# A change to a kernel

A Trainium2 kernel in raw Bass. Each change is traced through the code before it is run; then its result is given, and at the end why.

## The inputs

From the reference program:

~~~python
kernel_name = 'mk_vit_tower_d1_tok_img768_r4_f9647e'
~~~

The reference program's inputs, by name, type and shape:

~~~text
x: float32 [16, 3, 96, 96]
L0_tok_conv_w: float32 [192, 3, 16, 16]
L0_tok_conv_b: float32 [192]
L0_tok_pos_table: float32 [1024, 192]
L0_attn_norm1_w: float32 [192]
L0_attn_in_proj_W: float32 [192, 1025]
L0_attn_conv_w: float32 [640, 4]
L0_attn_conv_b: float32 [640]
L0_attn_dt_bias: float32 [1]
L0_attn_A_log: float32 [1]
L0_attn_D: float32 [1]
L0_attn_ssm_norm_w: float32 [384]
L0_attn_out_proj_W: float32 [384, 192]
L0_attn_norm2_w: float32 [192]
L0_attn_mlp_W1: float32 [192, 768]
L0_attn_mlp_W2: float32 [768, 192]
L0_ffn_Wg: float32 [192, 8]
L0_ffn_W1: float32 [8, 192, 384]
L0_ffn_b1: float32 [8, 384]
L0_ffn_W2: float32 [8, 384, 192]
L0_ffn_b2: float32 [8, 192]
~~~

## The kernel

This version passes the check below. Parts that the changes do not touch are left out, as marked.

~~~python
from contextlib import ExitStack
import concourse.bass as bass
from concourse import mybir
ALU = mybir.AluOpType
ACT = mybir.ActivationFunctionType
F32 = mybir.dt.float32
F32R = mybir.dt.float32r
U32 = mybir.dt.uint32
P = 128
IMAGES, LENGTH = 16, 36
T = IMAGES * LENGTH
D = 192
REST = D - P
PATCH_CHUNKS = 768 // P
INNER = 384
IC = INNER // P
STATE = 128
TAPS = 4
PROJ = 2 * INNER + 2 * STATE + 1
FF = 768
FC = FF // P
# ... lines 22 to 24 left out
EPS = 1e-5
TILES = [(k * P, min(P, T - k * P)) for k in range((T + P - 1) // P)]
NT = len(TILES)
HALF_TILES = [range(0, 2), range(2, NT)]
HALVES = [(0, 2 * P), (2 * P, T - 2 * P)]
PER = 3
GROUP = PER * LENGTH
GROUPS = [(g * GROUP, min(GROUP, T - g * GROUP)) for g in range((T + GROUP - 1) // GROUP)]
NG = len(GROUPS)
FULL = T // GROUP
LAST = T - FULL * GROUP
B_, C_, X0 = 0, 1, 2
CONV_SRC = [3, 4, 0, 1, 2]
PROJ_COL = [INNER + P * s for s in CONV_SRC] + [P * j for j in range(IC)]
NQ = len(CONV_SRC)
ITEMS = [(0, 0), (1, 0), (2, 0), (3, 0), (0, 1), (1, 1), (2, 1), (3, 1)] + \
# ... lines 41 to 48 left out
V_DTB = V_SSM + IC
# ... lines 50 to 57 left out
def build(nc, patches, posbias, vectors, in_proj, out_proj, mlp1, mlp2, first, second, b2, out):
    with ExitStack() as ctx:
        def sb(name, shape, dt=F32):
            return ctx.enter_context(nc.sbuf_tensor(name, shape, dt))
        def sem(name):
            return ctx.enter_context(nc.semaphore(name))
        bank = [ctx.enter_context(nc.psum_tensor(f"bank{i}", [P, 512], F32)) for i in range(8)]
        TILE_BANK = bank[0:5]
        WORK = bank[5:8]
        TURN = [(bank[0][:, 0:256], bank[1][0:REST, 0:256]), (bank[2][:, 0:320], bank[3][0:REST, 0:320])]
        PROJ_RING = [bank[5], bank[6], bank[7], bank[1]]
# ... lines 69 to 75 stand in the diff
            return first_bank[0:m, n * GROUP:n * GROUP + m] if n < 4 else \
                second_bank[0:m, (n - 4) * GROUP:(n - 4) * GROUP + m]
        pt = sb("pt", [P, PATCH_CHUNKS, T + D])
        pos = sb("pos", [P, NT + 1, D])
        vec = sb("vec", [P, V_ALL])
        w_in = sb("w_in", [P, 2, PROJ])
        w_out = sb("w_out", [P, IC, D])
        w_m1 = sb("w_m1", [P, 2, FF])
        w_m2 = sb("w_m2", [P, FC, D])
# ... lines 85 to 87 left out
        in_h = sb("in_h", [P, 2, PROJ], F32R)
        in_l = sb("in_l", [P, 2, PROJ], F32R)
        out_h = sb("out_h", [P, IC, D], F32R)
        out_l = sb("out_l", [P, IC, D], F32R)
        m1_h = sb("m1_h", [P, 2, FF], F32R)
        m1_l = sb("m1_l", [P, 2, FF], F32R)
        m2 = sb("m2", [P, FC, 2, D], F32R)
# ... lines 95 to 100 left out
        ident = sb("ident", [P, P])
        upto = sb("upto", [GROUP, GROUP])
        after = sb("after", [GROUP, GROUP])
# ... lines 104 to 107 left out
        h0 = sb("h0", [P, NT, D])
        xln = sb("xln", [P, NT, D])
        rows = sb("rows", [P, NT, D])
        res = sb("res", [P, NT, D])
# ... lines 112 to 116 left out
        ss3 = sb("ss3", [P, NT])
        ss4 = sb("ss4", [P, NT])
# ... lines 119 to 124 left out
        conv = hid[:, 0:NQ, :]
# ... lines 126 to 138 left out
        dt_ln = sb("dt_ln", [GROUP, NG])
        dt_pos = sb("dt_pos", [GROUP, NG])
        dt = sb("dt", [GROUP, NG])
        exp_a = sb("exp_a", [GROUP, 1])
        da = sb("da", [GROUP, NG])
        da_after, decay, mix = (
            t[0:GROUP, :, :].rearrange("p k n -> p (k n)")[:, 0:NG * GROUP].rearrange("p (g n) -> p g n", g=NG)
            for t in (rows, res, acc))
        xt = xraw[0:GROUP, :, :].rearrange("p q t -> p (q t)")[:, 0:NG * INNER].rearrange(
            "p (g c) -> p g c", g=NG)
        scoreT = rows[0:EXPERTS, :, :].rearrange("e k n -> e (k n)")[:, 0:T]
        cwT = res[0:EXPERTS, :, :].rearrange("e k n -> e (k n)")[:, 0:T]
# ... lines 151 to 155 left out
        top_f = sb("top_f", [P, NT, 2])
        gap = sb("gap", [P, NT])
        th = sb("th", [P, NT])
        prob = sb("prob", [P, NT, 2])
        chosen = sb("chosen", [P, NT, 2, EXPERTS])
# ... lines 161 to 167 stand in the diff
        ld_cb2, ld_cb3, ld_cb, st_gate = sem("ld_cb2"), sem("ld_cb3"), sem("ld_cb"), sem("st_gate")
        stored = sem("stored")
        pool_own, act_own, dve_own = sem("pool_own"), sem("act_own"), sem("dve_own")
        consts, skip_ready, zeroed = sem("consts"), sem("skip_ready"), sem("zeroed")
# ... lines 172 to 174 left out
        m2_hi, m2_lo = sem("m2_hi"), sem("m2_lo")
# ... lines 176 to 178 left out
        tok_done, h0_done = sem("tok_done"), sem("h0_done")
        base_ready, power_done = sem("base_ready"), sem("power_done")
        xln_done, rows_done = sem("xln_done"), sem("rows_done")
        turned, turned_hi, turned_lo = sem("turned"), sem("turned_hi"), sem("turned_lo")
# ... lines 183 to 189 stand in the diff
        g_done, mix_raw, mix_done = sem("g_done"), sem("mix_raw"), sem("mix_done")
        xt_done, xt_even, xt_odd = sem("xt_done"), sem("xt_even"), sem("xt_odd")
        y_done, yz_done, yz_hi, yz_lo = sem("y_done"), sem("yz_done"), sem("yz_hi"), sem("yz_lo")
        yz_sq, yz_sum = sem("yz_sq"), sem("yz_sum")
        ss3_sum, ss3_most, ss3_base = sem("ss3_sum"), sem("ss3_most"), sem("ss3_base")
        out_done, res_done, ss4_done = sem("out_done"), sem("res_done"), sem("ss4_done")
# ... lines 196 to 207 left out
        UPS = 2 * HC
        LAG = 2
        PERIODS = EXPERTS - 2
        def w1_at(e):
# ... lines 212 to 220 stand in the diff
        @block.sync
        def _(sp):
            for c in range(PATCH_CHUNKS):
                sp.dma_start(pt[:, c, :], patches[c]).then_inc(ld_patch[c], 16)
                if c == 1:
# ... lines 226 to 233 stand in the diff
            sp.dma_start(w_m1[:, :, :], mlp1).then_inc(ld_m1, 16)
            sp.dma_start(w_m2[:, :, :], mlp2).then_inc(ld_m2, 16)
            for e in range(2):
                sp.dma_start(w_e1[e][:, :], first[e]).then_inc(ld_e1[e], 16)
                sp.dma_start(w_e2[e][:, :, :], second[e]).then_inc(ld_e2[e], 16)
            sp.wait_ge(up_used, MLP_UPS + UPS + HC)
            sp.dma_start(w_e1[0][:, :], first[2]).then_inc(ld_e1[0], 16)
            sp.wait_ge(cwT_copy, 2)
            sp.dma_start(gate_rows[:, :], cwT).then_inc(st_gate, 16)
            sp.wait_ge(st_gate, 16)
            def gate_weights(e, landed):
                sp.dma_start(cb[:, e * T:(e + 1) * T], gate_rows[e:e + 1, :].broadcast_to([P, T]))\
                    .then_inc(landed, 16)
            gate_weights(2, ld_cb2)
            sp.wait_ge(ex_lo, w2_at(0))
            sp.dma_start(w_e2[0][:, :, :], second[2]).then_inc(ld_e2[0], 16)
            sp.wait_ge(up_used, MLP_UPS + 2 * UPS)
            sp.dma_start(w_e1[1][:, :], first[3]).then_inc(ld_e1[1], 16)
            gate_weights(3, ld_cb3)
            sp.wait_ge(ex_lo, w2_at(1))
            sp.dma_start(w_e2[1][:, :, :], second[3]).then_inc(ld_e2[1], 16)
            for e in range(4, EXPERTS):
                gate_weights(e, ld_cb)
            with sp.Fori(0, PERIODS // 2 - 1) as i:
                for s in range(2):
                    sp.wait_ge(up_used, i * (2 * UPS) + (MLP_UPS + (s + 3) * UPS))
                    sp.dma_start(w_e1[s][:, :], first[bass.ds(i * 2 + (s + 4), 1), :, :].rearrange(
                        "a p n -> (a p) n")).then_inc(ld_e1[s], 16)
                    sp.wait_ge(ex_lo, i * 4 + (2 * s + 7))
# ... lines 263 to 265 left out
            for k, (t0, m) in enumerate(TILES):
                sp.wait_ge(sum_done, k + 1)
                sp.dma_start(out[t0:t0 + m, :], acc[0:m, k, :]).then_inc(stored, 16)
            sp.wait_ge(stored, 16 * NT)
        @block.gpsimd
        def _(pool):
            own = [0]
            def link(ins):
                own[0] += 1
                ins.then_inc(pool_own, 1)
                pool.wait_ge(pool_own, own[0])
            g = nc.gpsimd
            def power(t, a, b):
                g.tensor_tensor(t[:, a:b], t[:, a:b], minus_half[:, 0:b - a], ALU.pow).then_inc(power_done, 1)
            link(g.memset(ident[:, :], 0.0))
            g.affine_select(out=ident[:, :], in_=ident[:, :], compare_op=ALU.not_equal, fill=1.0, base=0,
                            pattern=[[-1, P]], channel_multiplier=1).then_inc(consts, 1)
            g.memset(ones[:, :], 1.0).then_inc(consts, 1)
            g.memset(minus_half[:, :], -0.5).then_inc(consts, 1)
            for m, low, high in ((upto, (0, 0), (0, 1)), (after, (-1, -1), (LENGTH - 1, 0))):
                v = m[:, :].rearrange("r (j c) -> r j c", j=PER)
                link(g.memset(m[:, :], 1.0))
                link(g.affine_select(out=v, in_=v, compare_op=ALU.is_ge, fill=0.0, base=low[0],
                                     pattern=[[-LENGTH, PER], [low[1], LENGTH]], channel_multiplier=1))
                g.affine_select(out=v, in_=v, compare_op=ALU.is_ge, fill=0.0, base=high[0],
                                pattern=[[LENGTH, PER], [high[1], LENGTH]],
                                channel_multiplier=-1).then_inc(consts, 1)
            g.iota(column[:, :], pattern=[[1, EXPERTS]], base=0, channel_multiplier=0,
                   allow_small_or_imprecise_dtypes=True).then_inc(consts, 1)
            g.memset(cs[:, :].bitcast(F32), 0.0).then_inc(zeroed, 1)
            g.memset(b2s[:, :, :].bitcast(F32), 0.0).then_inc(b2_zeroed, 1)
            pool.wait_ge(ld_vec, 16)
            pool.wait_ge(consts, 6)
            g.tensor_scalar(skip[:, :], ident[0:GROUP, 0:GROUP], vec[0:GROUP, V_D:V_D + 1], 0.0, ALU.mult,
                            ALU.add).then_inc(skip_ready, 1)
            for n, tiles in enumerate(HALF_TILES):
# ... lines 302 to 308 stand in the diff
                g.tensor_scalar(b2s[row:row + EXPERTS, 0, :], b2_sb[row:row + EXPERTS, :], 1.0, 0.0, ALU.mult,
                                ALU.add).then_inc(b2_hi, 1)
            pool.wait_ge(b2_hi, 2)
            g.tensor_tensor(b2s[0:EXPERTS, 1, :], b2_sb[0:EXPERTS, :], b2s[0:EXPERTS, 0, :].bitcast(F32),
                            ALU.subtract).then_inc(b2_ready, 1)
            pool.wait_ge(ld_m1, 16)
            for j, col in enumerate((V_N2A, V_N2C)):
                n2 = vec[:, col:col + 1]
                g.tensor_scalar(m1_h[:, j, :], w_m1[:, j, :], n2, 0.0, ALU.mult, ALU.add).then_inc(m1_hi, 1)
                pool.wait_ge(m1_hi, j + 1)
                link(g.tensor_scalar(w_m1[:, j, :], w_m1[:, j, :], n2, 0.0, ALU.mult, ALU.add))
# ... lines 320 to 326 stand in the diff
            g.tensor_tensor(decay[:, 0:FULL, :], decay[:, 0:FULL, :],
                            upto[:, :].rearrange("r (a c) -> r a c", a=1).broadcast_to([GROUP, FULL, GROUP]),
                            ALU.mult).then_inc(decay_done, 1)
            g.tensor_tensor(decay[0:LAST, FULL, 0:LAST], decay[0:LAST, FULL, 0:LAST], upto[0:LAST, 0:LAST],
                            ALU.mult).then_inc(decay_done, 1)
            for n, (t0, m) in enumerate(GROUPS):
# ... lines 333 to 358 stand in the diff
                                e1_h[s][:, :, :].rearrange("p a n -> p (a n)").bitcast(F32),
                                ALU.subtract).then_inc(ex_lo, 1)
            def low2(s, count):
                pool.wait_ge(ex_hi, count)
                g.tensor_tensor(e2[s][:, :, 1, :], w_e2[s][:, :, :], e2[s][:, :, 0, :].bitcast(F32),
                                ALU.subtract).then_inc(ex_lo, 1)
# ... lines 365 to 367 left out
            for n, tiles in enumerate(HALF_TILES):
                pool.wait_ge(base_ready, 3 + n)
                power(rstd, tiles.start, tiles.stop)
# ... lines 371 to 374 left out
            g.tensor_scalar(cs[0:EXPERTS, :], cwT, 1.0, 0.0, ALU.mult, ALU.add).then_inc(cwT_hi, 1)
            pool.wait_ge(cwT_hi, 1)
            g.tensor_tensor(cs[32:SPREAD, :], cwT, cs[0:EXPERTS, :].bitcast(F32), ALU.subtract)\
# ... lines 378 to 387 left out
        def _(act):
            a = nc.scalar
            own = [0]
            def link(ins):
                own[0] += 1
                ins.then_inc(act_own, 1)
                act.wait_ge(act_own, own[0])
            a.preload_act_table_set("natural_log_exp_and_others")
            act.wait_ge(ld_vec, 16)
            a.activation(exp_a[:, :], vec[0:GROUP, V_ALOG:V_ALOG + 1], ACT.Exp).then_inc(a_ready, 1)
            act.wait_ge(ld_in, 16)
            for j, v in enumerate((V_N1A, V_N1C)):
                a.activation(in_h[:, j, :], w_in[:, j, :], ACT.Copy, scale=vec[:, v:v + 1]).then_inc(in_hi, 1)
            act.wait_ge(ld_out, 16)
            for c in range(IC):
                a.activation(out_h[:, c, :], w_out[:, c, :], ACT.Copy,
                             scale=vec[:, V_SSM + c:V_SSM + c + 1]).then_inc(out_hi, 1)
            def turn_high(n):
                t0, m = HALVES[n % 2]
                srcA, srcB = TURN[n % 2]
                act.wait_ge(turned, n + 1)
                a.copy(xa_h[:, t0:t0 + m], srcA).then_inc(turned_hi, 1)
                a.copy(xc[0:REST, t0:t0 + m], srcB).then_inc(turned_hi, 1)
# ... lines 411 to 417 stand in the diff
                    return
                w = V_CONVW + CONV_SRC[q] * TAPS + TAPS - 1
                b = V_CONVB + CONV_SRC[q]
                a.copy(xraw[:, q, t0:t0 + m], src)
                a.activation(conv[:, q, t0:t0 + m], src, ACT.Identity, scale=vec[:, w:w + 1],
                             bias=vec[:, b:b + 1]).then_inc(proj_used, 1)
            turn_high(0)
            take_item(0)
            take_item(1)
            turn_high(1)
            for n in range(2, 6):
                take_item(n)
            act.wait_ge(dtr_done, 1)
            for (t0, m), src in zip(HALVES, DT_ROW):
                a.copy(dt_row[:, t0:t0 + m], src).then_inc(dtr_read, 1)
            take_item(6)
            take_item(7)
            act.wait_ge(dt_in, 1)
            link(a.activation(dt_abs[:, :], dtv[:, :], ACT.Abs))
            link(a.activation(dt_exp[:, :], dt_abs[:, :], ACT.Exp, scale=-1.0))
            a.activation(dt_ln[:, :], dt_exp[:, :], ACT.Ln, bias=1.0).then_inc(dt_soft, 1)
# ... lines 439 to 449 stand in the diff
                act.wait_ge(conv_done, q + 1)
# ... lines 451 to 473 stand in the diff
                    act.wait_ge(ss4_done, k)
                a.activation(squares[0:m, :], res[0:m, k, :], ACT.Square, accum_out=ss4[0:m, k:k + 1])\
                    .then_inc(ss4_done, 1)
                if k == NT - 2:
# ... lines 478 to 483 left out
            def high1(s, loads):
                act.wait_ge(ld_e1[s], loads)
                a.copy(e1_h[s][:, :, :].rearrange("p a n -> p (a n)"), w_e1[s][:, 0:EXPERT_W1])\
                    .then_inc(ex_hi, 1)
            def high2(s, loads):
                act.wait_ge(ld_e2[s], loads)
                a.copy(e2[s][:, :, 0, :], w_e2[s][:, :, :]).then_inc(ex_hi, 1)
# ... lines 491 to 503 left out
            def expert_high(s, j, before):
# ... lines 505 to 510 left out
                a.copy(hid_h[:, s * HC + c, t0:t0 + m], hid[:, s * HC + c, t0:t0 + m]).then_inc(hid_hi, 1)
# ... lines 512 to 518 left out
            for (t0, m), bk in zip(HALVES, (bank[1], bank[4])):
                a.copy(scoreT[:, t0:t0 + m], bk[0:EXPERTS, 0:m]).then_inc(gate_read, 1)
# ... lines 521 to 531 left out
            for t0, t1, bk in GATE_T:
                a.copy(cwT[:, t0:t1], bk[0:EXPERTS, 0:t1 - t0]).then_inc(cwT_copy, 1)
# ... lines 534 to 556 left out
        def _(dve):
# ... lines 558 to 562 left out
            def link(ins):
                step(ins)
                dve.wait_ge(dve_own, own[0])
            for small in (mv, rstd, ustd, ss3, ss4, dtv, gs):
                step(v.memset(small[:], 1.0))
            dve.wait_ge(ld_vec, 16)
            wg = vec[:, V_WGA:V_ALL].rearrange("p (a e) -> p a e", a=2)
            link(v.tensor_copy(wg_h[:, :, :], wg))
            v.tensor_tensor(wg_l[:, :, :], wg, wg_h[:, :, :].bitcast(F32), ALU.subtract).then_inc(wg_ready, 1)
            for j, (w, r) in enumerate(((V_N1A, P), (V_N1C, REST))):
# ... lines 573 to 585 stand in the diff
                dve.wait_ge(h0_done, k + 1)
                link(v.bn_stats(stats[0:m, k, :], h0[0:m, k, :]))
                ins = v.bn_aggr(mv[0:m, k, :], stats[0:m, k, :])
                (link if last else step)(ins)
            def embed_base(tiles):
                a, b = tiles.start, tiles.stop
                v.tensor_scalar(ustd[:, a:b], mv[:, a:b, 1], 1.0 + EPS, EPS * EPS, ALU.mult, ALU.add)\
                    .then_inc(base_ready, 1)
            def embed_rows(n):
                dve.wait_ge(power_done, POW_U + n + 1)
                for k in HALF_TILES[n]:
                    m = TILES[k][1]
                    v.tensor_scalar(rows[0:m, k, :], h0[0:m, k, :], mv[0:m, k, 0:1], ustd[0:m, k:k + 1],
                                    ALU.subtract, ALU.mult).then_inc(rows_done, 1)
            def turn_low(n):
# ... lines 601 to 603 left out
                v.tensor_tensor(xa_l[:, t0:t0 + m], srcA, xa_h[:, t0:t0 + m].bitcast(F32), ALU.subtract)\
                    .then_inc(turned_lo, 1)
                dve.wait_ge(turned_hi, 2 * n + 2)
                v.tensor_tensor(xc[REST:P, t0:t0 + m], srcB, xc[0:REST, t0:t0 + m].bitcast(F32),
                                ALU.subtract).then_inc(turned_lo, 1)
            embed(0)
            embed(1)
# ... lines 611 to 616 stand in the diff
            embed(3)
            embed(4)
            for k in (3, 4):
                m = TILES[k][1]
                dve.wait_ge(h0_done, k + 1)
                step(v.bn_stats(stats[0:m, k, :], h0[0:m, k, :]))
            turn_low(0)
            dve.wait_ge(dve_own, own[0])
            for k in (3, 4):
                m = TILES[k][1]
                step(v.bn_aggr(mv[0:m, k, :], stats[0:m, k, :]))
            dve.wait_ge(dve_own, own[0])
            link(v.tensor_scalar(rstd[:, :], mv[:, :, 1], EPS, None, ALU.add))
            embed_base(HALF_TILES[1])
            embed_rows(1)
            dve.wait_ge(power_done, POW_X + 1)
            for k, (t0, m) in enumerate(TILES[0:2]):
                v.tensor_scalar(xln[0:m, k, :], h0[0:m, k, :], mv[0:m, k, 0:1], rstd[0:m, k:k + 1],
                                ALU.subtract, ALU.mult).then_inc(xln_done, 1)
            turn_low(1)
            for k in range(2, NT):
                m = TILES[k][1]
                v.tensor_scalar(xln[0:m, k, :], h0[0:m, k, :], mv[0:m, k, 0:1], rstd[0:m, k:k + 1],
                                ALU.subtract, ALU.mult).then_inc(xln_done, 1)
            for c in range(IC):
                dve.wait_ge(out_hi, c + 1)
                v.scalar_tensor_tensor(out_l[:, c, :], w_out[:, c, :], vec[:, V_SSM + c:V_SSM + c + 1],
                                       out_h[:, c, :].bitcast(F32), ALU.mult, ALU.subtract).then_inc(out_lo, 1)
            def tap(qs, items, k):
                for n, (q, item) in enumerate(zip(qs, items)):
# ... lines 647 to 649 left out
                    if k == 1:
                        dve.wait_ge(proj_used, item)
                    else:
                        dve.wait_ge(tapped, tap_count[q])
                    ins = v.scalar_tensor_tensor(cv[:, :, k:], xv[:, :, 0:LENGTH - k], vec[:, w:w + 1],
                                                 cv[:, :, k:], ALU.mult, ALU.add)
# ... lines 656 to 662 left out
            tap((B_, C_), (5, 6), 1)
            tap((B_, C_), (5, 6), 2)
            dve.wait_ge(dtc_done, 1)
            link(v.tensor_scalar(dtv[:, 0:FULL], DT_COL[0:GROUP, 0:FULL], vec[0:GROUP, V_DTB:V_DTB + 1], None,
                                 ALU.add))
            v.tensor_scalar(dtv[0:LAST, FULL:NG], DT_COL[0:LAST, FULL:NG], vec[0:LAST, V_DTB:V_DTB + 1], None,
                            ALU.add).then_inc(dt_in, 1)
            tap((B_, C_), (5, 6), 3)
            dve.wait_ge(dt_in, 1)
            link(v.tensor_scalar(dt_pos[:, :], dtv[:, :], 0.0, None, ALU.max))
            dve.wait_ge(dt_soft, 1)
# ... lines 674 to 679 stand in the diff
                tap((X0 + 2,), (10,), k)
# ... lines 681 to 692 stand in the diff
                    dve.wait_ge(y_done, n + 1)
                    src = work(n)[:, 0:IC * m].rearrange("p (c t) -> p c t", c=IC)
                    v.tensor_tensor(yz[:, :, t0:t0 + m], src, zs[:, :, t0:t0 + m], ALU.mult)\
                        .then_inc(yz_done, 1)
                if 1 <= n <= NG:
                    t0, m = GROUPS[n - 1]
# ... lines 699 to 729 stand in the diff
            turn_low(2)
            residual(4)
            mlp_rows(1)
            def split_hidden(n):
                h, c = divmod(n, FC)
                t0, m = HALVES[h]
                dve.wait_ge(up_used, n + 1)
                link(v.tensor_copy(hid_h[:, c, t0:t0 + m], hid[:, c, t0:t0 + m]))
                v.tensor_tensor(hid_l[:, c, t0:t0 + m], hid[:, c, t0:t0 + m],
                                hid_h[:, c, t0:t0 + m].bitcast(F32), ALU.subtract).then_inc(hid_split, 1)
# ... lines 740 to 743 left out
            def second_residual(k):
                m = TILES[k][1]
                dve.wait_ge(mlp_done, k + 1)
                v.tensor_tensor(acc[0:m, k, :], TILE_BANK[k][0:m, 0:D], h0[0:m, k, :], ALU.add)\
                    .then_inc(h1_half, 1)
                dve.wait_ge(h1_half, k + 1)
                v.tensor_tensor(acc[0:m, k, :], TILE_BANK[k][0:m, D:2 * D], acc[0:m, k, :], ALU.add)\
# ... lines 751 to 754 left out
            def second_base(tiles):
                a, b = tiles.start, tiles.stop
                v.tensor_scalar(rstd[:, a:b], mv[:, a:b, 1], EPS, None, ALU.add).then_inc(base_ready, 1)
            def expert_rows(n):
                dve.wait_ge(power_done, POW_2 + n + 1)
                for k in HALF_TILES[n]:
                    m = TILES[k][1]
                    v.tensor_scalar(rows[0:m, k, :], acc[0:m, k, :], mv[0:m, k, 0:1], rstd[0:m, k:k + 1],
                                    ALU.subtract, ALU.mult).then_inc(rows_done, 1)
# ... lines 764 to 774 left out
            def weigh(e, s, j, before):
# ... lines 776 to 784 left out
                v.tensor_tensor(hid[:, s * HC + c, t0:t0 + m], hid[:, s * HC + c, t0:t0 + m], weight,
                                ALU.mult).then_inc(scaled, 1)
# ... lines 787 to 805 left out
            v.tensor_tensor(gap[:, :], top[:, :, 0], top[:, :, 1], ALU.subtract).then_inc(gap_done, 1)
# ... lines 807 to 814 left out
            dve.wait_ge(consts, 6)
# ... lines 816 to 825 left out
            v.tensor_tensor(cw[:, :, :], share[:, :, 0, :], share[:, :, 1, :], ALU.add).then_inc(cw_done, 1)
# ... lines 827 to 831 left out
            def combine(k):
# ... lines 833 to 835 left out
                v.scalar_tensor_tensor(acc[0:m, k, :], TILE_BANK[k][0:m, 0:D], cw[0:m, k, 0:1],
                                       acc[0:m, k, :], ALU.mult, ALU.add).then_inc(y0_half, 1)
            def combine_rest(k):
                m = TILES[k][1]
                dve.wait_ge(y0_half, k + 1)
                v.scalar_tensor_tensor(acc[0:m, k, :], TILE_BANK[k][0:m, D:2 * D], cw[0:m, k, 0:1],
                                       acc[0:m, k, :], ALU.mult, ALU.add).then_inc(y0_used, 1)
# ... lines 843 to 880 left out
        def _(pe):
            mm = nc.tensor.matmul
            turn_to = nc.tensor.transpose
            for c in range(PATCH_CHUNKS):
                pe.wait_ge(ld_patch[c], 16)
                for k, (t0, m) in enumerate(TILES):
                    ins = mm(TILE_BANK[k][0:m, 0:D], pt[:, c, t0:t0 + m], pt[:, c, T:T + D],
                             start=(c == 0), stop=(c == PATCH_CHUNKS - 1))
                    if c == PATCH_CHUNKS - 1:
                        ins.then_inc(tok_done, 1)
            def turn(n):
                at0, width = HALVES[n % 2]
                toA, toB = TURN[n % 2]
                for k in HALF_TILES[n % 2]:
                    t0, m = TILES[k]
                    at = t0 - at0
                    pe.wait_ge(rows_done, NT * (n // 2) + k + 1)
                    turn_to(toA[:, at:at + m], rows[0:m, k, 0:P], ident[0:m, 0:m])
                    ins = turn_to(toB[:, at:at + m], rows[0:m, k, P:D], ident[0:m, 0:m])
                ins.then_inc(turned, 1)
            def product192(dst, w_h, w_l, c0, n, t0, m):
                wah, wch = w_h[:, 0, c0:c0 + n], w_h[:, 1, c0:c0 + n]
                wal, wcl = w_l[:, 0, c0:c0 + n], w_l[0:REST, 1, c0:c0 + n]
                mm(dst, wah, xa_h[:, t0:t0 + m], start=True, stop=False)
                mm(dst, wah, xa_l[:, t0:t0 + m], start=False, stop=False)
                mm(dst, wal, xa_h[:, t0:t0 + m], start=False, stop=False)
                mm(dst, wch, xc[:, t0:t0 + m], start=False, stop=False)
                return mm(dst, wcl, xc[0:REST, t0:t0 + m], start=False, stop=True)
# ... lines 909 to 917 stand in the diff
            pe.wait_ge(turned_lo, 2)
            item(0)
            item(1)
            turn(1)
            item(2)
            item(3)
            pe.wait_ge(turned_lo, 4)
            item(4)
            item(5)
            for (t0, m), dst in zip(HALVES, DT_ROW):
                ins = product192(dst, in_h, in_l, PROJ - 1, 1, t0, m)
            ins.then_inc(dtr_done, 1)
            item(6)
            item(7)
            pe.wait_ge(dtr_read, 2)
            for n, (t0, m) in enumerate(GROUPS):
                ins = mm(DT_COL[0:m, n:n + 1], dt_row[:, t0:t0 + m], ones[0:1, :], start=True, stop=True)
            ins.then_inc(dtc_done, 1)
            item(8)
            item(9)
# ... lines 938 to 969 stand in the diff
                for c in range(IC):
                    ins = mm(work(n)[:, c * m:(c + 1) * m], xt[0:m, n, c * P:(c + 1) * P],
                             mix[0:m, n, 0:m], start=True, stop=True)
                ins.then_inc(y_done, 1)
            def square_sums(n):
                pe.wait_ge(yz_done, n + 4)
                for at, k in enumerate(HALF_TILES[n]):
                    t0, m = TILES[k]
                    pe.wait_ge(yz_sum, covering(k))
                    ins = mm(SUMS[n][0:m, at:at + 1], yz2[:, 0, t0:t0 + m], ones[:, :], start=True, stop=True)
                ins.then_inc(ss3_sum, 1)
            def output(k):
                t0, m = TILES[k]
                pe.wait_ge(yz_lo, covering(k))
                dst = TILE_BANK[k][0:m, 0:D]
                for c in range(IC):
                    mm(dst, yz_h[:, c, t0:t0 + m], out_h[:, c, :], start=(c == 0), stop=False)
# ... lines 987 to 995 stand in the diff
            pe.wait_ge(out_lo, IC)
            output(0)
            mixed(4)
            output(1)
            square_sums(0)
            mixed(5)
# ... lines 1002 to 1009 stand in the diff
                for c in range(chunks):
                    pair = w[:, c, :, :].rearrange("p a n -> p (a n)")
                    mm(both, hid_h[:, chunk0 + c, t0:t0 + m], pair, start=start and c == 0, stop=False)
                    ins = mm(high, hid_l[:, chunk0 + c, t0:t0 + m], w[:, c, 0, :], start=False,
# ... lines 1014 to 1017 left out
            for n in range(MLP_UPS):
# ... lines 1019 to 1026 left out
                product192(work(n)[:, 0:m], m1_h, m1_l, c * P, P, t0, m).then_inc(up_done, 1)
            pe.wait_ge(m2_lo, 1)
            for k in range(NT):
                if k == NT - 1:
                    turn(4)
                pe.wait_ge(hid_split, FC if k in HALF_TILES[0] else 2 * FC)
                down(k, m2, FC, 0, True, True).then_inc(mlp_done, 1)
# ... lines 1034 to 1036 left out
            def up(s, j, before):
# ... lines 1038 to 1040 left out
                product192(work(j)[:, 0:m], e1_h[s], e1_l[s], c * P, P, t0, m).then_inc(up_done, 1)
# ... lines 1042 to 1051 left out
            gate(1, bank[4]).then_inc(gate_done, 1)
# ... lines 1053 to 1105 left out
def _position_ids():
    import numpy as np
    side, n = 32, 6
    boundaries = np.arange(1.0 / side, 1.0, 1.0 / side, dtype=np.float32)
    frac = np.arange(0.0, 1.0 - 1e-06, 1.0 / n, dtype=np.float32)
    at = np.searchsorted(boundaries, frac, side="right")
    return (at[:, None] * side + at).reshape(-1)
def kernel(**inputs):
    import numpy as np
    import concourse.bacc as bacc
    from concourse.bass_utils import run_bass_kernel_spmd
    x = {n: np.asarray(a) for n, a in inputs.items()}
    def spread(v):
        return np.broadcast_to(np.reshape(v, (1, -1)), (P, np.size(v)))
    def twice(w):
        rest = w[P:D]
        return np.stack([w[0:P], np.concatenate([rest, rest])], axis=1)
    def chunked(w):
        return np.reshape(w, (-1, P, w.shape[1])).transpose(1, 0, 2)
    patches = x["x"].reshape(IMAGES, 3, 6, 16, 6, 16).transpose(1, 3, 5, 0, 2, 4)
    patches = patches.reshape(PATCH_CHUNKS, P, T)
# ... lines 1127 to 1133 stand in the diff
        np.reshape(x["L0_attn_conv_b"], (NQ, P)).T,
        twice(x["L0_attn_norm1_w"][:, None])[:, :, 0],
        twice(x["L0_attn_norm2_w"][:, None])[:, :, 0],
        np.reshape(x["L0_attn_ssm_norm_w"], (IC, P)).T,
        spread(x["L0_attn_dt_bias"]), spread(x["L0_attn_A_log"]), spread(x["L0_attn_D"]),
        twice(x["L0_ffn_Wg"]).reshape(P, 2 * EXPERTS)], axis=1)
    first = np.stack([np.concatenate([
        twice(x["L0_ffn_W1"][e]).reshape(P, EXPERT_W1),
        np.reshape(x["L0_ffn_b1"][e], (HC, P)).T], axis=1) for e in range(EXPERTS)])
    arrays = {
        "patches": np.concatenate([patches, tok_w], axis=2),
        "posbias": posbias,
        "vectors": vectors,
        "in_proj": twice(x["L0_attn_in_proj_W"]),
        "out_proj": chunked(x["L0_attn_out_proj_W"]),
        "mlp1": twice(x["L0_attn_mlp_W1"]),
        "mlp2": chunked(x["L0_attn_mlp_W2"]).reshape(P, FC * D),
        "first": first,
        "second": np.stack([chunked(w).reshape(P, EXPERT_W2) for w in x["L0_ffn_W2"]]),
# ... lines 1153 to 1163 left out
~~~

## The check

Each version is built for the chip and then run in the instruction-level simulator with its race detector on. The run must end, and the outputs must be finite and agree with the reference within bounds. A version can fail by a data race, a semaphore race, a deadlock, NaN or inf, wrong values, a read of memory that it has not written, or a refusal by the build. The simulator fills memory that was never written with NaN and refuses most reads of bytes that still belong to an earlier tile.

## Change 1, to the kernel above

~~~diff
--- before.py
+++ after.py
@@ -69,7 +69,10 @@
         DT_ROW = [bank[4][0:1, 0:256], bank[0][0:1, 0:320]]
         DT_COL = bank[2]
         SUMS = [bank[5], bank[6]]
-        XT = [bank[0], bank[3]]
+        SEG = [bank[4], bank[2]]
+        G = [bank[3], bank[0]]
+        LAST_ITEMS = [bank[4], bank[2]]
+        XT = [bank[1], bank[3], bank[0], bank[7]]
         WEIGHT1 = [bank[5], bank[6]]
         GATE_T = [(0, 512, bank[3]), (512, T, bank[4])]
         def scan_pair(n, m, first_bank, second_bank):
@@ -161,7 +164,8 @@
         share = sb("share", [P, NT, 2, EXPERTS])
         cw = sb("cw", [P, NT, EXPERTS])
         ld_patch = [sem(f"ld_patch{c}") for c in range(PATCH_CHUNKS)]
-        ld_pos, ld_vec, ld_in, ld_out = sem("ld_pos"), sem("ld_vec"), sem("ld_in"), sem("ld_out")
+        ld_pos, ld_pos_rest = sem("ld_pos"), sem("ld_pos_rest")
+        ld_vec, ld_in, ld_out = sem("ld_vec"), sem("ld_in"), sem("ld_out")
         ld_m1, ld_m2, ld_b2 = sem("ld_m1"), sem("ld_m2"), sem("ld_b2")
         ld_e1 = [sem("ld_e10"), sem("ld_e11")]
         ld_e2 = [sem("ld_e20"), sem("ld_e21")]
@@ -183,7 +187,7 @@
         proj_done, proj_used = sem("proj_done"), sem("proj_used")
         dtr_done, dtr_read, dtc_done, dt_in, dt_soft = (sem("dtr_done"), sem("dtr_read"), sem("dtc_done"),
                                                         sem("dt_in"), sem("dt_soft"))
-        a_ready, da_in, da_ready = sem("a_ready"), sem("da_in"), sem("da_ready")
+        a_ready, da_in, da_ready, da_rest = sem("a_ready"), sem("da_in"), sem("da_ready"), sem("da_rest")
         seg_done, exp_done, decay_done = sem("seg_done"), sem("exp_done"), sem("decay_done")
         tapped, conv_done = sem("tapped"), sem("conv_done")
         silu_done = sem("silu_done")
@@ -212,9 +216,11 @@
             return 1 if isinstance(e, int) and e == 0 else e * 2
         def w2_at(e):
             return 2 * e + 2 if isinstance(e, int) and e == EXPERTS - 1 else e * 2 + 3
-        POW_U, POW_X, POW_3, POW_4, POW_2 = 0, 2, 3, 5, 7
+        POW_U, POW_X, POW_3, POW_4, POW_2 = 0, 2, (4, 6), (5, 7), 7
         def work(n):
             return WORK[n % len(WORK)]
+        def item_bank(n):
+            return PROJ_RING[n % 4] if n < len(ITEMS) - 2 else LAST_ITEMS[n - len(ITEMS) + 2]
         def covering(k):
             return -(-(TILES[k][0] + TILES[k][1]) // GROUP)
         block = ctx.enter_context(nc.Block())
@@ -226,8 +232,9 @@
                     sp.dma_start(vec[:, :], vectors).then_inc(ld_vec, 16)
                 if c == 2:
                     sp.dma_start(w_in[:, :, :], in_proj).then_inc(ld_in, 16)
-                if c == PATCH_CHUNKS - 1:
-                    sp.dma_start(pos[:, :, :], posbias).then_inc(ld_pos, 16)
+                if c == PATCH_CHUNKS - 2:
+                    sp.dma_start(pos[:, 0:3, :], posbias[:, 0:3, :]).then_inc(ld_pos, 16)
+            sp.dma_start(pos[:, 3:NT + 1, :], posbias[:, 3:NT + 1, :]).then_inc(ld_pos_rest, 16)
             sp.dma_start(w_out[:, :, :], out_proj).then_inc(ld_out, 16)
             sp.dma_start(b2_sb[0:EXPERTS, :], b2).then_inc(ld_b2, 16)
             sp.dma_start(b2_sb[32:SPREAD, :], b2).then_inc(ld_b2, 16)
@@ -302,7 +309,7 @@
                 pool.wait_ge(base_ready, n + 1)
                 power(ustd, tiles.start, tiles.stop)
             power(rstd, 0, NT)
-            pool.wait_ge(power_done, POW_3)
+            pool.wait_ge(power_done, POW_X + 1)
             pool.wait_ge(ld_b2, 32)
             pool.wait_ge(b2_zeroed, 1)
             for row in (0, 32):
@@ -320,7 +327,7 @@
                 g.tensor_tensor(m1_l[:, j, :], w_m1[:, j, :], m1_h[:, j, :].bitcast(F32), ALU.subtract)\
                     .then_inc(m1_lo, 1)
             pool.wait_ge(da_in, 1)
-            for n in range(NG):
+            for n in range(4):
                 g.tensor_scalar(da_after[:, n, :], after[:, :], da[:, n:n + 1], 0.0, ALU.mult, ALU.add)\
                     .then_inc(da_ready, 1)
             pool.wait_ge(exp_done, 3)
@@ -333,26 +340,34 @@
                 pool.wait_ge(mix_raw, n + 1)
                 g.tensor_tensor(mix[0:m, n, 0:m], mix[0:m, n, 0:m], skip[0:m, 0:m], ALU.add)\
                     .then_inc(mix_done, 1)
-            for n in range(NG):
+            pool.wait_ge(ld_m2, 16)
+            g.tensor_scalar(m2[:, :, 0, :], w_m2[:, :, :], 1.0, 0.0, ALU.mult, ALU.add).then_inc(m2_hi, 1)
+            pool.wait_ge(m2_hi, 1)
+            g.tensor_tensor(m2[:, :, 1, :], w_m2[:, :, :], m2[:, :, 0, :].bitcast(F32), ALU.subtract)\
+                .then_inc(m2_lo, 1)
+            def squares_added(n):
                 t0, m = GROUPS[n]
                 pool.wait_ge(yz_sq, n + 1)
                 total = yz2[:, 0, t0:t0 + m]
                 link(g.tensor_tensor(total, total, yz2[:, 1, t0:t0 + m], ALU.add))
                 g.tensor_tensor(total, total, yz2[:, 2, t0:t0 + m], ALU.add).then_inc(yz_sum, 1)
-                if n == NG - 2:
-                    pool.wait_ge(ss3_base, 1)
-                    power(ss3, 0, 2)
+            def mlp_factors(n):
+                tiles = HALF_TILES[n]
+                pool.wait_ge(ss4_done, tiles.stop)
+                t = ss4[:, tiles.start:tiles.stop]
+                link(g.tensor_scalar(t, t, 1.0 / D, EPS, ALU.mult, ALU.add))
+                power(ss4, tiles.start, tiles.stop)
+            for n in range(4):
+                squares_added(n)
+            pool.wait_ge(ss3_base, 1)
+            power(ss3, 0, 2)
+            squares_added(4)
+            squares_added(5)
+            mlp_factors(0)
             pool.wait_ge(ss3_most, 1)
             pool.wait_ge(ss3_base, 2)
             power(ss3, 2, NT)
-            for n, tiles in enumerate(HALF_TILES):
-                pool.wait_ge(ss4_done, tiles.stop)
-                s = ss4[:, tiles.start:tiles.stop]
-                link(g.tensor_scalar(s, s, 1.0 / D, EPS, ALU.mult, ALU.add))
-                power(ss4, tiles.start, tiles.stop)
-            pool.wait_ge(m2_hi, 1)
-            g.tensor_tensor(m2[:, :, 1, :], w_m2[:, :, :], m2[:, :, 0, :].bitcast(F32), ALU.subtract)\
-                .then_inc(m2_lo, 1)
+            mlp_factors(1)
             def low1(s, count):
                 pool.wait_ge(ex_hi, count)
                 g.tensor_tensor(e1_l[s][:, :, :].rearrange("p a n -> p (a n)"), w_e1[s][:, 0:EXPERT_W1],
@@ -411,7 +426,7 @@
             def take_item(n):
                 q, h = ITEMS[n]
                 t0, m = HALVES[h]
-                src = PROJ_RING[n % 4][:, 0:m]
+                src = item_bank(n)[:, 0:m]
                 act.wait_ge(proj_done, n + 1)
                 if q >= NQ:
                     a.activation(zs[:, q - NQ, t0:t0 + m], src, ACT.Silu).then_inc(proj_used, 1)
@@ -439,11 +454,11 @@
             take_item(8)
             take_item(9)
             act.wait_ge(seg_done, 1)
-            a.activation(decay[:, 0:4, :].rearrange("p g t -> p (g t)"), bank[3][0:GROUP, 0:4 * GROUP],
+            a.activation(decay[:, 0:4, :].rearrange("p g t -> p (g t)"), SEG[0][0:GROUP, 0:4 * GROUP],
                          ACT.Exp).then_inc(exp_done, 1)
             act.wait_ge(seg_done, 2)
-            a.activation(decay[:, 4, :], bank[0][0:GROUP, 0:GROUP], ACT.Exp).then_inc(exp_done, 1)
-            a.activation(decay[0:LAST, FULL, 0:LAST], bank[0][0:LAST, GROUP:GROUP + LAST], ACT.Exp)\
+            a.activation(decay[:, 4, :], SEG[1][0:GROUP, 0:GROUP], ACT.Exp).then_inc(exp_done, 1)
+            a.activation(decay[0:LAST, FULL, 0:LAST], SEG[1][0:LAST, GROUP:GROUP + LAST], ACT.Exp)\
                 .then_inc(exp_done, 1)
             a.preload_act_table_set("silu_and_others")
             def silu(q):
@@ -451,23 +466,24 @@
                 a.activation(conv[:, q, :], conv[:, q, :], ACT.Silu).then_inc(silu_done, 1)
             silu(B_)
             silu(C_)
-            for n in range(10, 14):
-                take_item(n)
-            for c in range(IC):
-                silu(X0 + c)
-            take_item(14)
-            take_item(15)
+            silu(X0)
+            silu(X0 + 1)
+            take_item(10)
+            take_item(11)
+            silu(X0 + 2)
+            take_item(12)
+            take_item(13)
             for n in range(0, NG, 2):
                 m = GROUPS[n][1]
                 act.wait_ge(xt_done, n + 1)
-                a.copy(xt[0:m, n, :], XT[0][0:m, 0:INNER]).then_inc(xt_even, 1)
+                a.copy(xt[0:m, n, :], XT[n % 4][0:m, 0:INNER]).then_inc(xt_even, 1)
+                if n < 4:
+                    take_item(14 + n // 2)
             a.preload_act_table_set("gelu_and_others")
             for n, (t0, m) in enumerate(GROUPS):
                 act.wait_ge(yz_done, n + 1)
                 a.activation(yz2[:, :, t0:t0 + m], yz[:, :, t0:t0 + m], ACT.Square).then_inc(yz_sq, 1)
                 a.copy(yz_h[:, :, t0:t0 + m], yz[:, :, t0:t0 + m]).then_inc(yz_hi, 1)
-            act.wait_ge(ld_m2, 16)
-            a.copy(m2[:, :, 0, :], w_m2[:, :, :]).then_inc(m2_hi, 1)
             for k, (t0, m) in enumerate(TILES):
                 act.wait_ge(res_done, k + 1)
                 if k:
@@ -573,13 +589,15 @@
                 dve.wait_ge(in_hi, j + 1)
                 v.scalar_tensor_tensor(in_l[0:r, j, :], w_in[0:r, j, :], vec[0:r, w:w + 1],
                                        in_h[0:r, j, :].bitcast(F32), ALU.mult, ALU.subtract).then_inc(in_lo, 1)
+            def add_bias(a, b):
+                link(v.tensor_tensor(pos[:, a + 1:b + 1, :], pos[:, a + 1:b + 1, :],
+                                     pos[:, 0:1, :].broadcast_to([P, b - a, D]), ALU.add))
             dve.wait_ge(ld_pos, 16)
-            link(v.tensor_tensor(pos[:, 0:NT, :], pos[:, 0:NT, :],
-                                 pos[:, NT:NT + 1, :].broadcast_to([P, NT, D]), ALU.add))
+            add_bias(0, 2)
             def embed(k):
                 m = TILES[k][1]
                 dve.wait_ge(tok_done, k + 1)
-                v.tensor_tensor(h0[0:m, k, :], TILE_BANK[k][0:m, 0:D], pos[0:m, k, :], ALU.add)\
+                v.tensor_tensor(h0[0:m, k, :], TILE_BANK[k][0:m, 0:D], pos[0:m, k + 1, :], ALU.add)\
                     .then_inc(h0_done, 1)
             def embed_stats(k, last):
                 m = TILES[k][1]
@@ -611,6 +629,8 @@
             embed_stats(0, False)
             embed_stats(1, True)
             embed_base(HALF_TILES[0])
+            dve.wait_ge(ld_pos_rest, 16)
+            add_bias(2, NT)
             embed(2)
             embed_stats(2, False)
             embed_rows(0)
@@ -674,6 +694,11 @@
             link(v.tensor_tensor(dt[:, :], dt_pos[:, :], dt_ln[:, :], ALU.add))
             dve.wait_ge(a_ready, 1)
             v.tensor_scalar(da[:, :], dt[:, :], exp_a[:, 0:1], -1.0, ALU.mult, ALU.mult).then_inc(da_in, 1)
+            dve.wait_ge(da_in, 1)
+            dve.wait_ge(consts, 6)
+            for n in range(4, NG):
+                v.tensor_scalar(da_after[:, n, :], after[:, :], da[:, n:n + 1], None, ALU.mult)\
+                    .then_inc(da_rest, 1)
             for k in range(1, TAPS):
                 tap((X0, X0 + 1), (7, 8), k)
             for k in range(1, TAPS):
@@ -681,12 +706,20 @@
             for n, (t0, m) in enumerate(GROUPS):
                 dve.wait_ge(g_done, 1 if n < 4 else 2)
                 dve.wait_ge(decay_done, 2 if n == FULL else 1)
-                v.scalar_tensor_tensor(mix[0:m, n, 0:m], scan_pair(n, m, bank[4], bank[2]), dt[0:m, n:n + 1],
+                v.scalar_tensor_tensor(mix[0:m, n, 0:m], scan_pair(n, m, G[0], G[1]), dt[0:m, n:n + 1],
                                        decay[0:m, n, 0:m], ALU.mult, ALU.mult).then_inc(mix_raw, 1)
             for n in range(1, NG, 2):
                 m = GROUPS[n][1]
                 dve.wait_ge(xt_done, n + 1)
-                v.tensor_copy(xt[0:m, n, :], XT[1][0:m, 0:INNER]).then_inc(xt_odd, 1)
+                v.tensor_copy(xt[0:m, n, :], XT[n % 4][0:m, 0:INNER]).then_inc(xt_odd, 1)
+            dve.wait_ge(xln_done, NT)
+            dve.wait_ge(proj_used, len(ITEMS))
+            def residual(k):
+                m = TILES[k][1]
+                dve.wait_ge(power_done, POW_3[0 if k in HALF_TILES[0] else 1])
+                dve.wait_ge(out_done, k + 1)
+                v.scalar_tensor_tensor(res[0:m, k, :], TILE_BANK[k][0:m, 0:D], ss3[0:m, k:k + 1],
+                                       xln[0:m, k, :], ALU.mult, ALU.add).then_inc(res_done, 1)
             for n in range(NG + 2):
                 if n < NG:
                     t0, m = GROUPS[n]
@@ -699,31 +732,25 @@
                     dve.wait_ge(yz_hi, n)
                     v.tensor_tensor(yz_l[:, :, t0:t0 + m], yz[:, :, t0:t0 + m],
                                     yz_h[:, :, t0:t0 + m].bitcast(F32), ALU.subtract).then_inc(yz_lo, 1)
-                if n == NG - 1:
+                if n == NG - 2:
                     dve.wait_ge(ss3_sum, 1)
                     v.tensor_scalar(ss3[:, 0:2], SUMS[0][:, 0:2], 1.0 / INNER, EPS, ALU.mult, ALU.add)\
                         .then_inc(ss3_base, 1)
+                if n == NG:
+                    residual(0)
+                    residual(1)
             dve.wait_ge(ss3_sum, 2)
             v.tensor_scalar(ss3[:, 2:NT - 1], SUMS[1][:, 0:NT - 3], 1.0 / INNER, EPS, ALU.mult, ALU.add)\
                 .then_inc(ss3_most, 1)
             m = TILES[-1][1]
             v.tensor_scalar(ss3[0:m, NT - 1:NT], SUMS[1][0:m, NT - 3:NT - 2], 1.0 / INNER, EPS, ALU.mult,
                             ALU.add).then_inc(ss3_base, 1)
-            def residual(k):
-                m = TILES[k][1]
-                dve.wait_ge(power_done, POW_3 + (1 if k in HALF_TILES[0] else 2))
-                dve.wait_ge(out_done, k + 1)
-                v.scalar_tensor_tensor(res[0:m, k, :], TILE_BANK[k][0:m, 0:D], ss3[0:m, k:k + 1],
-                                       xln[0:m, k, :], ALU.mult, ALU.add).then_inc(res_done, 1)
             def mlp_rows(n):
-                dve.wait_ge(power_done, POW_4 + n + 1)
+                dve.wait_ge(power_done, POW_4[n])
                 for k in HALF_TILES[n]:
                     m = TILES[k][1]
                     v.tensor_scalar(rows[0:m, k, :], res[0:m, k, :], ss4[0:m, k:k + 1], None, ALU.mult)\
                         .then_inc(rows_done, 1)
-            dve.wait_ge(xln_done, NT)
-            residual(0)
-            residual(1)
             mlp_rows(0)
             residual(2)
             residual(3)
@@ -909,9 +936,9 @@
             def item(n):
                 q, h = ITEMS[n]
                 t0, m = HALVES[h]
-                if n >= 4:
+                if 4 <= n < len(ITEMS) - 2:
                     pe.wait_ge(proj_used, n - 3)
-                product192(PROJ_RING[n % 4][:, 0:m], in_h, in_l, PROJ_COL[q], P, t0, m).then_inc(proj_done, 1)
+                product192(item_bank(n)[:, 0:m], in_h, in_l, PROJ_COL[q], P, t0, m).then_inc(proj_done, 1)
             pe.wait_ge(consts, 6)
             turn(0)
             pe.wait_ge(in_lo, 2)
@@ -938,32 +965,41 @@
             item(10)
             item(11)
             for n, (t0, m) in enumerate(GROUPS):
-                pe.wait_ge(da_ready, n + 1)
-                ins = mm(scan_pair(n, m, bank[3], bank[0]), da_after[0:m, n, 0:m], upto[0:m, 0:m],
+                if n < 4:
+                    pe.wait_ge(da_ready, n + 1)
+                else:
+                    pe.wait_ge(da_rest, n - 3)
+                ins = mm(scan_pair(n, m, SEG[0], SEG[1]), da_after[0:m, n, 0:m], upto[0:m, 0:m],
                          start=True, stop=True)
                 if n in (3, NG - 1):
                     ins.then_inc(seg_done, 1)
             item(12)
             item(13)
+            pe.wait_ge(exp_done, 3)
+            item(14)
+            item(15)
             pe.wait_ge(silu_done, 2)
             for n, (t0, m) in enumerate(GROUPS):
-                ins = mm(scan_pair(n, m, bank[4], bank[2]), conv[:, B_, t0:t0 + m], conv[:, C_, t0:t0 + m],
+                ins = mm(scan_pair(n, m, G[0], G[1]), conv[:, B_, t0:t0 + m], conv[:, C_, t0:t0 + m],
                          start=True, stop=True)
                 if n in (3, NG - 1):
                     ins.then_inc(g_done, 1)
-            item(14)
-            item(15)
             pe.wait_ge(silu_done, NQ)
-            pe.wait_ge(exp_done, 3)
             for n, (t0, m) in enumerate(GROUPS):
-                if n >= 2:
-                    pe.wait_ge(xt_odd if n % 2 else xt_even, n // 2)
+                if n in (0, 3):
+                    pe.wait_ge(proj_used, 12)
+                elif n in (1, 2):
+                    pe.wait_ge(mix_raw, 4 if n == 1 else NG)
+                else:
+                    pe.wait_ge(xt_odd if n % 2 else xt_even, 1)
                 for c in range(IC):
-                    ins = turn_to(XT[n % 2][0:m, c * P:(c + 1) * P], conv[:, X0 + c, t0:t0 + m], ident[:, :])
+                    ins = turn_to(XT[n % 4][0:m, c * P:(c + 1) * P], conv[:, X0 + c, t0:t0 + m], ident[:, :])
                 ins.then_inc(xt_done, 1)
             def mixed(n):
                 t0, m = GROUPS[n]
                 pe.wait_ge(xt_odd if n % 2 else xt_even, n // 2 + 1)
+                if n == 2:
+                    pe.wait_ge(xt_odd, 2)
                 pe.wait_ge(mix_done, n + 1)
                 if n >= 3:
                     pe.wait_ge(yz_done, n - 2)
@@ -987,9 +1023,10 @@
                     mm(dst, yz_h[:, c, t0:t0 + m], out_l[:, c, :], start=False, stop=False)
                     ins = mm(dst, yz_l[:, c, t0:t0 + m], out_h[:, c, :], start=False, stop=(c == IC - 1))
                 ins.then_inc(out_done, 1)
-            pe.wait_ge(proj_used, len(ITEMS))
+            pe.wait_ge(proj_used, len(ITEMS) - 2)
             for n in range(4):
                 mixed(n)
+            pe.wait_ge(proj_used, len(ITEMS))
             pe.wait_ge(xt_even, NG // 2)
             pe.wait_ge(xt_odd, NG // 2)
             pe.wait_ge(mix_raw, NG)
@@ -1002,8 +1039,8 @@
             output(2)
             output(3)
             square_sums(1)
+            output(4)
             turn(2)
-            output(4)
             def down(k, w, chunks, chunk0, start, stop):
                 t0, m = TILES[k]
                 both, high = TILE_BANK[k][0:m, 0:2 * D], TILE_BANK[k][0:m, 0:D]
@@ -1127,7 +1164,7 @@
     tok_w = x["L0_tok_conv_w"].reshape(D, PATCH_CHUNKS, P).transpose(1, 2, 0)
     pos = x["L0_tok_pos_table"][_position_ids()]
     pos = np.concatenate([pos] * IMAGES + [np.zeros((NT * P - T, D), np.float32)])
-    posbias = np.concatenate([chunked(pos), np.broadcast_to(x["L0_tok_conv_b"], (P, 1, D))], axis=1)
+    posbias = np.concatenate([np.broadcast_to(x["L0_tok_conv_b"], (P, 1, D)), chunked(pos)], axis=1)
     column = lambda v: np.reshape(v, (P, 1))
     vectors = np.concatenate([
         np.reshape(x["L0_attn_conv_w"], (NQ, P, TAPS)).transpose(1, 0, 2).reshape(P, NQ * TAPS),
~~~

### Trace

1. Hunks in order.
- Bank lists: SEG=[4,2], G=[3,0], LAST_ITEMS=[4,2], XT=[1,3,0,7].
- Semaphores `ld_pos_rest` and `da_rest` are added.
- POW_3=(4,6), POW_4=(5,7), POW_2 stays 7; `item_bank` sends items 14 and 15 to banks 4 and 2.
- SP loads `pos` in two parts, bias first.
- Pool: POW_X+1 wait, four `da_after` groups instead of six, the `m2` high part moved here, powers reordered.
- ACT: new source banks, take_item and silu reordered, `m2` copy removed.
- DVE: split bias add, `da_after` 4 and 5, early `residual(0)` and `residual(1)`, new `proj_used` wait.
- PE: items 14/15 earlier, new transpose waits, `output(4)` before `turn(2)`.
- Host: `posbias` order.

2. Position table. The host puts bias at row 0 and tile k at k+1. `pos[:, 0:3, :]` brings bias and tiles 0, 1. `add_bias(0, 2)` writes rows 1..2 after `ld_pos` 16; `add_bias(2, NT)` writes rows 3..5 with a broadcast of 3 after `ld_pos_rest` 16, before `embed(2)`. `embed(k)` reads row k+1, and each add is linked. The condition c==4 occurs once in six trips. Closed.

3. Is any power count off? Pool order: ustd half 0 =1, half 1 =2, rstd =3, ss3[0:2] =4, ss4 half 0 =5, ss3[2:5] =6, ss4 half 1 =7. Residuals wait 4 and 6, `mlp_rows` waits 5 and 7, and POW_2+1=8 is the next power. The old `POW_3` wait was 3, which POW_X+1 equals. Every count matches.

4. Does `da_after` 4..5 have its operands? DVE waits `da_in` 1 on its own `da` write and `consts` 6, which covers `after` (ident, ones, minus_half, upto, after, column). It writes columns 432..647 of the `rows` alias; Pool writes 0..431. The earlier readers of `rows` are PE's turn(0) and turn(1); DVE passed `turn_low(1)`, whose `turned_hi` wait follows the transposes. PE waits `da_rest` n-3 = 1, 2. The pointer-scalar form is legal on VectorE.

5. SEG banks. Bank 4 held DT_ROW[0], and PE waited `dtr_read` 2. Bank 2 held DT_COL, read by DVE up to `dt_in`; group 4's matmul waits `da_rest`, later on DVE than those reads. ACT reads SEG after `seg_done` 1 and 2, in the matching banks. `item(14)` and `item(15)` overwrite banks 4 and 2 only after `exp_done` 3. Closed by that wait.

6. G banks. Bank 3 was TURN[1], drained by `turned_lo` 4. Bank 0 was DT_ROW[1], drained by `dtr_read` 2. DVE mixes groups 0..3 after `g_done` 1 from bank 3 while PE writes bank 0: different banks, so no collision of the kind the Trainium skill's PSUM page warns about.

7. XT banks, by trip. n=0 writes bank 1, last held by item 11 (11%4=3); `proj_used` 12 means it was read. n=1 writes bank 3 after `mix_raw` 4. n=2 writes bank 0 after `mix_raw` 6. n=3 writes bank 7, last item 10, covered by 12. n=4 returns to bank 1 after `xt_even` 1, n=5 to bank 3 after `xt_odd` 1. Copies use n%4, agreeing.

8. Can `mixed` hit a live bank? Work banks are 5, 6, 7. Items 12 and 13 leave 5 and 6 at `proj_used` 14. Bank 7 holds XT of n=3 until `xt_odd` 2, and `mixed(2)` waits exactly that. Later trips wait `yz_done` n-2. Before `output(0)` PE waits `proj_used` 16, `xt_even` 3, `xt_odd` 3 and `mix_raw` 6, so banks 0..4 are drained, items 14 and 15 included.

9. Who protects `zs`, now that items 14 and 15 come late? DVE's added `dve.wait_ge(proj_used, len(ITEMS))` stands before the multiply loop. That closes the read.

10. Does the front half deadlock? PE items 12 and 13 wait `proj_used` 9 and 10, which ACT supplies before the exponentials. ACT's silu of X0..X0+1 needs only taps that wait for `proj_used` up to 8; X0+2 needs 10. Items 10..13 are issued on PE before `silu_done` 2. ACT then waits `xt_done` 1, takes 14, waits 3, takes 15, waits 5. Trip 2 needs `mix_raw` 6, which DVE finishes before its odd copies. `mixed(3)` needs `yz_done` 1, behind `proj_used` 16, which ACT reaches after copy n=2; nothing there needs `mixed`. No cycle.

11. Second half. DVE n=4 waits `ss3_sum` 1. PE gets there through `mixed(4)`, `output(1)` (`yz_lo` covering(1)=3, supplied at n=3) and `square_sums(0)`: `yz_done` 4 and `yz_sum` 3, from Pool's first three calls. Pool's next wait, `ss3_base` 1, comes after four calls needing `yz_sq` 4, supplied from n=3. DVE then runs n=5 (`mixed(5)`) and n=6, and `residual(0)` needs power 4 and `out_done` 1. Pool's groups 4 and 5 need `yz_sq` 6, available from n=5. `square_sums(1)` needs `yz_sum` 6, which precedes `mlp_factors(0)`. That call needs `ss4_done` 2, from ACT after the two early residuals; DVE already issued them. `ss3_most` follows. No cycle.

12. Does early `residual` overwrite live data? `res` is `decay`; its last readers are DVE's own mixes, completed as seen through mix_raw, mix_done and y_done. `xln_done` 5 precedes the loop. `mlp_rows(0)`, writing `rows`, still follows both sums and the seg matmuls known through `g_done`. The storage of ACT's `squares` is left out; ACT now writes it possibly before `square_sums(1)`, and no printed line makes that a conflict.

13. SUMS. Bank 5 is written after `yz_done` 4 (`mixed(3)` read), bank 6 after `yz_done` 5. DVE reads bank 5 at n=4; the printed next write is an MLP product after `turn(2)`, which needs `rows_done` from later DVE work.

14. `output(4)` before `turn(2)`: it needs `yz_lo` 6 from n=6, before any residual, and uses bank 4; turn uses banks 0 and 1, after `mlp_rows(0)` follows residuals 0 and 1. Closed.

15. `m2` on Pool: SBUF operands only, the same tensor_scalar form as `m1_h`; `ld_m2` 16 precedes it, `m2_hi` 1 separates the subtraction, and PE waits `m2_lo`. SP's load of `w_m2` has no printed wait ahead of it. ACT's `ld_m2` wait went with the copy that needed it.

16. Weighing: no printed line yields a fault. The riskiest access is `mixed(2)` into bank 7 while the transpose of n=3 may be unread, closed by `pe.wait_ge(xt_odd, 2)`; next is the `zs` read, closed by DVE's `proj_used` wait. Left-out aliases keep some doubt. The forecast is a pass.

Verdict before the run: it passes the check (chance of passing: 86 in 100).

### Result

The version passed the check.

## Why change 1 passed

A near version failed with a data race:

~~~text
RaceCondition: Single-core race (core 0)
READ(pt) without proper synchronization with prior op WRITE(pt) which is Activation instruction #49, but this READ is only synchronized with Activation instructions through #48.
Prior Instruction I-392 : ACT Activation wait:S[proj_done]>=15 out=[dt.float32@pt_set+1152:[[4608, 128], [1, 256]]] in=[dt.float32@bank4_set:[[512, 128], [1, 256]], 0, 1, 0] func=ActivationFunctionType.Silu  update:S[proj_used]++1
[cut]
~~~

From that version to this one:

~~~diff
--- before.py
+++ after.py
@@ -714,4 +714,5 @@
                 v.tensor_copy(xt[0:m, n, :], XT[n % 4][0:m, 0:INNER]).then_inc(xt_odd, 1)
             dve.wait_ge(xln_done, NT)
+            dve.wait_ge(proj_used, len(ITEMS))
             def residual(k):
                 m = TILES[k][1]
~~~

The most delicate read is DVE's multiply by `zs[:, :, t0:t0 + m]`. Items 14 and 15 were moved into ACT's transpose-copy loop by `take_item(14 + n // 2)`. Before the change, PE held every `mixed` call behind `pe.wait_ge(proj_used, len(ITEMS))`, so `y_done` told DVE that all of `zs` was written. The change lowers that wait to `len(ITEMS) - 2`, or 14, and puts the full wait after `mixed(3)`. The first `y_done` therefore no longer covers the last two items.

The passing version restores the order on DVE with `dve.wait_ge(proj_used, len(ITEMS))`. Each item adds one, so 16 means that items 14 and 15 are complete.

The near version differs by that line alone. Its message names ACT's Silu with `S[proj_done]>=15`, from `bank4`, 256 columns, into `pt_set`: item 14. The reader's entry is cut; it is likely group 0's multiply, with `zs` likely lying inside `pt`. Synchronisation through #48 fits the `xt` copy of n=0, just ahead of item 14, which `mixed(0)` awaits by `xt_even`.

The rule comes from the message and the code: a read on another engine needs a semaphore path from the write's completion. The architecture page of the Trainium skill agrees: engines synchronise only through semaphores.

The trace in hindsight. The forecast was right. Step 9 decided it: it named the late items 14 and 15 and the DVE line whose absence fails in the near version. It did not say which earlier wait had protected the read, namely PE's `proj_used` wait of 16 before `mixed(0)`.

The recount gives NG = 6, `covering(1)` = 3, `covering(4)` = 6, power counts 4 to 7, and banks 1 and 7 for items 11 and 10.

Step 12 left the storage of `squares` open because its line is left out. The pass shows no conflict there in the simulator; it settles nothing about the chip. The deadlock questions of steps 10 and 11 are settled for the simulated run.

To carry over. When a producer's work is moved later and another engine's full-count wait is lowered, check every reader that was ordered only through that engine's later signal, and find the wait that now covers it.
